# A change to a kernel

A Trainium2 kernel in Tile for eight cores. Each change is traced through the code before it is run; then its result is given, and at the end why.

## The inputs

From the reference program:

~~~python
kernel_name = 'mk_decoder_preln_d1_seqx_r2_2489bd'
~~~

The reference program's inputs, by name, type and shape, before any split over the cores:

~~~text
x: bfloat16 [8, 100, 512]
ctx_1024: bfloat16 [8, 722, 512]
L0_attn_Wi: bfloat16 [512, 512]
L0_attn_bi: bfloat16 [512]
L0_attn_Wg: bfloat16 [512, 512]
L0_attn_bg: bfloat16 [512]
L0_attn_Wo: bfloat16 [512, 512]
L0_attn_bo: bfloat16 [512]
L0_xattn_gamma_media: bfloat16 [512]
L0_xattn_beta_media: bfloat16 [512]
L0_xattn_gamma_lat: bfloat16 [512]
L0_xattn_beta_lat: bfloat16 [512]
L0_xattn_Wq: bfloat16 [512, 1024]
L0_xattn_bq: bfloat16 [1024]
L0_xattn_Wkv: bfloat16 [512, 2048]
L0_xattn_bkv: bfloat16 [2048]
L0_xattn_Wo: bfloat16 [1024, 512]
L0_xattn_bo: bfloat16 [512]
L0_ffn_Wr: bfloat16 [512, 8]
L0_ffn_br: bfloat16 [8]
L0_ffn_W1: bfloat16 [8, 512, 2048]
L0_ffn_W2: bfloat16 [8, 2048, 512]
~~~

## The kernel

This version passes the check below.

~~~python
import numpy as np
import concourse.bass as bass
import concourse.tile as tile
from concourse.libnrt import PhysicalAddress, get_dma_mask_from_physical
from concourse.replica_groups import logical_to_physical_core_id
from concourse import mybir
BF = mybir.dt.bfloat16
F32 = mybir.dt.float32
U32 = mybir.dt.uint32
A = mybir.AluOpType
AF = mybir.ActivationFunctionType
X = mybir.AxisListType.X
ALL = ("core_a", "core_b", "hbm")
EPS = 1e-5
T, D, M, H, DH, FF, E = 100, 512, 722, 8, 128, 2048, 8
CAP = 128
def input_shard_spec():
    return {
        "x": (ALL, None, None),
        "ctx_1024": (ALL, None, None),
        "L0_ffn_W1": (("core_b", "hbm"), None, None),
        "L0_ffn_W2": (("core_b", "hbm"), None, None),
    }
def kernel(tc, ins, outs):
    nc = tc.nc
    bf16 = mybir.dt.np(BF)
    pid = nc.sync.partition_id()
    cb = np.zeros((128, 128 + 128 + 256), np.float32)
    cb[:, 0:128] = np.eye(128)
    cb[:, 128:256] = np.triu(np.ones((128, 128)), 1)
    cb[:, 256:512] = np.arange(1, 257)[None, :]
    t_cb = nc.inline_tensor(cb.astype(bf16), name="const_bf")
    cf = np.zeros((128, 128 + 8 + 16), np.float32)
    cf[:, 0:128] = np.eye(128)
    cf[:, 128:136] = np.arange(8)[None, :]
    cf[:, 136:152] = np.arange(128)[:, None] + 128 * np.arange(16)[None, :]
    t_cf = nc.inline_tensor(cf, name="const_f32")
    own = np.zeros((8, 24), np.float32)
    for c in range(8):
        own[c, 0:2] = 2 * (c % 4), 2 * (c % 4) + 1
        for b in range(8):
            own[c, 2 + b] = b // 4 == c // 4
            own[c, 10 + b] = b // 4 == c // 4 and b < c
    t_own = nc.inline_tensor(own, name="const_own")
    with (
        tc.sbuf_pool(name="w", bufs=1) as wp,
        tc.sbuf_pool(name="s", bufs=1) as sp,
        tc.sbuf_pool(name="rot", bufs=2) as rp,
        tc.psum_pool(name="psb", bufs=2) as psb,
        tc.psum_pool(name="psm", bufs=4) as psm,
    ):
        cnt = [0]
        def big(tag):
            cnt[0] += 1
            return psb.tile([128, 512], F32, name=f"{tag}{cnt[0]}", tag=tag)
        def mm():
            cnt[0] += 1
            return psm.tile([128, 512], F32, name=f"mm{cnt[0]}", tag="mm")
        def mmb():
            cnt[0] += 1
            return psm.tile([128, 1024], BF, name=f"mb{cnt[0]}", tag="mm")
        def W(shape, name, dt=BF):
            return wp.tile(shape, dt, name=name)
        def S(shape, name, dt=F32):
            return sp.tile(shape, dt, name=name)
        early_cm = tc.sbuf_pool(name="early", bufs=1)
        ep = early_cm.__enter__()
        def EW(shape, name, dt=BF):
            return ep.tile(shape, dt, name=name)
        man_cm = tc.manual_schedule(engines={mybir.EngineType.PE, mybir.EngineType.DVE, mybir.EngineType.Activation, mybir.EngineType.SP, mybir.EngineType.Pool})
        man_cm.__enter__()
        def load(dst, src):
            nc.sync.dma_start(out=dst, in_=src)
        def row(n):
            return ins[n][:].unsqueeze(0)
        def cols(n, d0, sz):
            return ins[n][d0:d0 + sz * 128].rearrange("(c p) -> c p", p=128)
        x_sb = S([T, D], "x_sb", BF)
        ctx_sb = EW([128, 6, D], "ctx_sb")
        cbt = W([128, 512], "cbt")
        prow_a = EW([8, 128], "prow_a")
        prow_b = EW([24, 128], "prow_b")
        wv = EW([128, 4, 1024], "wv")
        wgT = EW([128, 4, D], "wgT")
        wiT = EW([128, 4, D], "wiT")
        woT = EW([128, 4, D], "woT")
        wq = EW([128, 4, 1024], "wq")
        wkT = W([128, 8, D], "wkT")
        rows = W([128, 2048], "rows")
        cft = W([128, 152], "cft", F32)
        wr_b = W([128, 4, E], "wr_b")
        br_b = W([128, E], "br_b")
        owt = W([128, 24], "owt", F32)
        wxo = W([128, 8, D], "wxo")
        w1 = W([128, 2, 4, FF], "w1")
        w2 = W([128, 2, 16, D], "w2")
        wkv_d = ins["L0_xattn_Wkv"][:, :].rearrange("(c p) n -> p c n", p=128)
        wz = EW([128, 512], "wz")
        nc.vector.memset(wz[:], 0.0)
        ones = W([128, 128], "ones")
        nc.vector.memset(ones[:], 1.0)
        nc.vector.memset(rows[:], 0.0)
        def small(dst, src):
            nc.gpsimd.dma_start(out=dst, in_=src)
        load(x_sb[:], ins["x"][0, :, :])
        load(ctx_sb[:, 0:3, :], ins["ctx_1024"][0, 0:384, :].rearrange("(c p) d -> p c d", p=128))
        load(cbt[:, 0:128], t_cb[:, 0:128])
        nc.sync.dma_start_transpose(wgT[:], ins["L0_attn_Wg"][:, :])
        load(wv[:, :, 0:512], wkv_d[:, :, 1024:1536])
        nc.sync.dma_start_transpose(wiT[:], ins["L0_attn_Wi"][:, :])
        load(ctx_sb[:, 3:5, :], ins["ctx_1024"][0, 384:640, :].rearrange("(c p) d -> p c d", p=128))
        load(ctx_sb[0:82, 5, :], ins["ctx_1024"][0, 640:722, :])
        load(wv[:, :, 512:1024], wkv_d[:, :, 1536:2048])
        nc.sync.dma_start_transpose(woT[:], ins["L0_attn_Wo"][:, :])
        load(wq[:], ins["L0_xattn_Wq"][:, :].rearrange("(c p) n -> p c n", p=128))
        nc.sync.dma_start_transpose(wkT[:], ins["L0_xattn_Wkv"][:, 0:1024])
        load(cbt[:, 128:512], t_cb[:, 128:512])
        small(prow_a[0:4, :], cols("L0_xattn_gamma_media", 0, 4))
        small(prow_a[4:8, :], cols("L0_xattn_beta_media", 0, 4))
        small(rows[0:1, 0:512], row("L0_attn_bg"))
        small(rows[0:1, 512:1024], row("L0_attn_bi"))
        load(cft[:], t_cf[:, :])
        load(wr_b[:], ins["L0_ffn_Wr"][:, :].rearrange("(c p) n -> p c n", p=128))
        load(br_b[:], row("L0_ffn_br").partition_broadcast(128))
        load(owt[:], t_own[bass.ds(pid, 1), :].partition_broadcast(128))
        load(wxo[:], ins["L0_xattn_Wo"][:, :].rearrange("(c p) n -> p c n", p=128))
        for k in range(2):
            load(w1[:, k, :, :], ins["L0_ffn_W1"][k, :, :].rearrange("(c p) n -> p c n", p=128))
        for k in range(2):
            load(w2[:, k, :, :], ins["L0_ffn_W2"][k, :, :].rearrange("(c p) n -> p c n", p=128))
        idb = cbt[:, 0:128]
        tri = cbt[:, 128:256]
        iota1 = cbt[:, 256:512]
        idf = cft[:, 0:128]
        iota8 = cft[:, 128:136]
        colid = cft[:, 136:152]
        def more_small():
            small(rows[0:1, 1024:1536], row("L0_attn_bo"))
            small(prow_b[0:4, :], cols("L0_xattn_gamma_lat", 0, 4))
            small(prow_b[4:8, :], cols("L0_xattn_beta_lat", 0, 4))
            small(prow_b[8:16, :], cols("L0_xattn_bq", 0, 8))
            small(prow_b[16:24, :], cols("L0_xattn_bkv", 1024, 8))
            small(rows[0:1, 1536:2048], row("L0_xattn_bo"))
        nhalf = W([128, 8], "nhalf", F32)
        nc.gpsimd.memset(nhalf[:], -0.5)
        cmv = S([128, 6, 2], "cmv")
        nc.gpsimd.memset(cmv[:], 1.0)
        cT = W([128, 4, 768], "cT")
        lnT = W([128, 4, 128], "lnT")
        V = W([128, 7, H, 129], "V")
        onesd = W([128, 128], "onesd", F32)
        sende = S([T, 16], "sende", U32)
        def memsets():
            nc.gpsimd.memset(cT[:, :, M:768], 0.0)
            nc.gpsimd.memset(lnT[:, :, T:128], 0.0)
            nc.gpsimd.memset(V[:, :, :, 128:129], 1.0)
            nc.gpsimd.memset(onesd[:], -1.0 / D)
        nc.scalar.preload_act_table(AF.Exp)
        def warm(n):
            pw = mm()
            for _ in range(n):
                nc.tensor.matmul(pw[:], lhsT=ones[:], rhs=wz[:], start=True, stop=True)
        def ln_stats(src, name, k1=1.0, k2=EPS):
            st = S([T, 6], name + "_st")
            mv = S([T, 2], name + "_mv")
            r = S([T, 1], name + "_r")
            nc.vector.bn_stats(st[:], src)
            nc.vector.bn_aggr(mv[:], st[:])
            ve = S([T, 1], name + "_ve")
            nc.vector.tensor_scalar(ve[:], mv[:, 1:2], k1, k2, A.mult, A.add)
            nc.gpsimd.tensor_tensor(r[:], ve[:], nhalf[:T, 0:1], A.pow)
            return mv, r
        def normalize(dst, src, mv, r):
            nc.vector.tensor_scalar(dst, src, mv[:, 0:1], r[:], A.subtract, A.mult)
        cst = S([128, 6, 6], "cst")
        cve = S([128, 6], "cve")
        cr = S([128, 6], "cr")
        cn = EW([128, 6, D], "cn")
        nrow = [128, 128, 128, 128, 128, 82, T]
        def media_bn(j):
            nc.vector.bn_stats(cst[:nrow[j], j, :], ctx_sb[:nrow[j], j, :])
        def media_aggr(j):
            nc.vector.bn_aggr(cmv[:nrow[j], j, :], cst[:nrow[j], j, :])
        def media_rstd(j0, j1):
            nc.vector.tensor_scalar(cve[:, j0:j1].unsqueeze(2), cmv[:, j0:j1, 1:2], EPS, None, A.add)
            nc.gpsimd.tensor_tensor(cr[:, j0:j1], cve[:, j0:j1], nhalf[:, j0:j1], A.pow)
        def media_norm(j0, j1):
            for j in range(j0, j1):
                rr = nrow[j]
                nc.vector.tensor_scalar(cn[:rr, j, :], ctx_sb[:rr, j, :], cmv[:rr, j, 0:1], cr[:rr, j:j + 1], A.subtract, A.mult)
        def media_T(j0, j1):
            c0, c1 = j0 * 128, min(j1 * 128, M)
            w = (j1 - j0) * 128
            cnt[0] += 1
            pts = [psb.tile([128, 1024], BF, name=f"mt{cnt[0]}{t}", tag=t) for t in ("sa", "sb")]
            for c in range(4):
                for j in range(j0, j1):
                    rr = nrow[j]
                    o = c % 2 * w + (j - j0) * 128
                    nc.tensor.transpose(pts[c // 2][:, o:o + rr], cn[:rr, j, c * 128:(c + 1) * 128], idb[:rr, :rr])
            def evac():
                for c in range(4):
                    v = pts[c // 2][:, c % 2 * w:c % 2 * w + c1 - c0]
                    if c < 2:
                        nc.vector.tensor_scalar(cT[:, c, c0:c1], v, gm[:, c:c + 1], bm[:, c:c + 1], A.mult, A.add)
                    else:
                        nc.scalar.activation(cT[:, c, c0:c1], v, AF.Identity, bias=bm[:, c:c + 1], scale=gm[:, c:c + 1])
            return evac
        def transpose_act(src):
            pt = mmb()
            for c in range(4):
                nc.tensor.transpose(pt[:, c * T:(c + 1) * T], src[:, c * 128:(c + 1) * 128], idb[:T, :T])
            return pt
        def vblock(j, n):
            rr = nrow[j]
            p = mm()
            for dc in range(4):
                lh = cT[:, dc, j * 128:j * 128 + rr] if j < 6 else lnT[:, dc, 0:T]
                nc.tensor.matmul(p[:rr, :], lhsT=lh, rhs=wv[:, dc, n * 512:(n + 1) * 512], start=(dc == 0), stop=(dc == 3))
            nc.scalar.copy(V[:rr, j, n * 4:n * 4 + 4, 0:128], p[:rr, :].rearrange("p (h d) -> p h d", h=4))
        xnT = S([128, 4, T], "xnT", BF)
        def proj(wt, bias_off):
            p = mm()
            for c in range(4):
                for dc in range(4):
                    nc.tensor.matmul(p[:, c * T:(c + 1) * T], lhsT=wt[:, dc, c * 128:(c + 1) * 128], rhs=xnT[:, dc, :], start=(dc == 0), stop=False)
                nc.tensor.matmul(p[:, c * T:(c + 1) * T], lhsT=rows[:, bias_off + c * 128:bias_off + (c + 1) * 128], rhs=ones[:, 0:T], start=False, stop=True)
            return p
        pidp = nc.tensor.partition_id()
        half = pidp // 4
        warm(9)
        mv, r = ln_stats(x_sb[:], "lnx")
        media_bn(0)
        xn = S([T, D], "xn", BF)
        normalize(xn[:], x_sb[:], mv, r)
        media_aggr(0)
        media_rstd(0, 1)
        media_bn(1)
        media_aggr(1)
        media_rstd(1, 2)
        memsets()
        pt = transpose_act(xn)
        nc.scalar.copy(xnT[:], pt[:, 0:400].rearrange("p (c t) -> p c t", c=4))
        media_norm(0, 1)
        pa_ = mmb()
        nc.tensor.transpose(pa_[:, 0:8], prow_a[:], idb[:8, :8])
        pcol_a = EW([128, 8], "pcol_a", F32)
        nc.vector.tensor_copy(pcol_a[:], pa_[:, 0:8])
        gm, bm = pcol_a[:, 0:4], pcol_a[:, 4:8]
        media_norm(1, 2)
        media_T(0, 1)()
        pg = proj(wgT, 0)
        media_bn(2)
        media_aggr(2)
        media_rstd(2, 3)
        more_small()
        media_T(1, 2)()
        th = S([128, 400], "th")
        nc.scalar.activation(th[:], pg[:, 0:400], AF.Tanh, scale=0.5)
        gg = S([128, 4, T], "gg")
        nc.vector.tensor_scalar(gg[:].rearrange("p c t -> p (c t)"), th[:], 0.5, 0.5, A.mult, A.add)
        nc.vector.memset(gg[:, :, 0:1], 0.0)
        vblock(0, 0)
        media_norm(2, 3)
        vblock(1, 0)
        media_T(2, 3)()
        pu = proj(wiT, 512)
        for j in range(3, 6):
            media_bn(j)
        for j in range(3, 6):
            media_aggr(j)
        media_rstd(3, 6)
        vblock(2, 0)
        wu = S([128, 400], "wu")
        nc.vector.scalar_tensor_tensor(wu[:], th[:], 1.0, pu[:, 0:400], A.subtract, A.mult)
        hT = S([128, 4, T], "hT", BF)
        nc.vector.tensor_tensor_scan(hT[:].rearrange("p c t -> p (c t)"), gg[:].rearrange("p c t -> p (c t)"), wu[:], 0.0, A.mult, A.add)
        vblock(0, 1)
        vblock(1, 1)
        vblock(2, 1)
        media_norm(3, 6)
        bo2 = rows[:, 1024:1536]
        nc.vector.tensor_scalar(bo2, bo2, -2.0, None, A.mult)
        media_T(3, 6)()
        po1 = mm()
        for c in range(4):
            nc.tensor.matmul(po1[:T, :], lhsT=hT[:, c, :], rhs=woT[:, c, :], start=(c == 0), stop=False)
        nc.tensor.matmul(po1[:T, :], lhsT=ones[:, 0:T], rhs=bo2, start=False, stop=True)
        x1 = S([T, D], "x1")
        nc.vector.scalar_tensor_tensor(x1[:], po1[:T, :], -0.5, x_sb[:], A.mult, A.add)
        vblock(3, 0)
        vblock(4, 0)
        mv, r = ln_stats(x1[:], "ln1", 1.0 + EPS, EPS * EPS)
        pb_ = mmb()
        nc.tensor.transpose(pb_[:, 0:24], prow_b[:], idb[:24, :24])
        vblock(5, 0)
        pcol_b = W([128, 24], "pcol_b", F32)
        nc.vector.tensor_copy(pcol_b[:], pb_[:, 0:24])
        gl, bl, bv = pcol_b[:, 0:4], pcol_b[:, 4:8], pcol_b[:, 16:24]
        bqs = EW([128, 8], "bqs", F32)
        nc.vector.tensor_scalar(bqs[:], pcol_b[:, 8:16], DH ** -0.5, None, A.mult)
        ln = S([T, D], "ln", BF)
        normalize(ln[:], x1[:], mv, r)
        vblock(3, 1)
        ptl = [mmb(), mmb()]
        for c in range(4):
            nc.tensor.transpose(ptl[c // 2][:, c % 2 * T:(c % 2 + 1) * T], ln[:, c * 128:(c + 1) * 128], idb[:T, :T])
        for c in range(4):
            src = ptl[c // 2][:, c % 2 * T:(c % 2 + 1) * T]
            if c < 2:
                nc.vector.tensor_scalar(lnT[:, c, 0:T], src, gl[:, c:c + 1], bl[:, c:c + 1], A.mult, A.add)
            else:
                nc.scalar.activation(lnT[:, c, 0:T], src, AF.Identity, bias=bl[:, c:c + 1], scale=gl[:, c:c + 1])
        vblock(4, 1)
        qT = S([128, H, T], "qT", BF)
        def qhalf(hh):
            p = mm()
            for k in range(4):
                h = hh * 4 + k
                for dc in range(4):
                    nc.tensor.matmul(p[:, k * T:(k + 1) * T], lhsT=wq[:, dc, h * 128:(h + 1) * 128], rhs=lnT[:, dc, 0:T], start=(dc == 0), stop=(dc == 3))
            nc.vector.scalar_tensor_tensor(qT[:, hh * 4:hh * 4 + 4, :], p[:, 0:400].rearrange("p (k t) -> p k t", k=4), DH ** -0.5, bqs[:, hh * 4:hh * 4 + 4].unsqueeze(2).to_broadcast([128, 4, T]), A.mult, A.add)
        us = {}
        def u_head(h):
            p = mm()
            for dc in range(4):
                nc.tensor.matmul(p[:, dc * T:(dc + 1) * T], lhsT=wkT[:, h, dc * 128:(dc + 1) * 128], rhs=qT[:, h, :], start=True, stop=True)
            u = rp.tile([128, 4, T], BF, name=f"u{h}", tag="u", bufs=3)
            nc.vector.tensor_copy(u[:], p[:, 0:400].rearrange("p (c t) -> p c t", c=4))
            us[h] = u
        Ps = {}
        def sim_head(h):
            ps = [big("sa"), big("sb")]
            P = rp.tile([128, 7, T], BF, name=f"P{h}", tag="P", bufs=3)
            for g, (c0, c1) in enumerate(((0, 4), (4, 7))):
                for c in range(c0, c1):
                    for dc in range(4):
                        lh = cT[:, dc, c * 128:(c + 1) * 128] if c < 6 else lnT[:, dc, :]
                        nc.tensor.matmul(ps[g][:, (c - c0) * T:(c - c0 + 1) * T], lhsT=lh, rhs=us[h][:, dc, :], start=(dc == 0), stop=(dc == 3))
                v = ps[g][:, 0:(c1 - c0) * T]
                nc.vector.tensor_scalar(v, v, 60.0, -60.0, A.min, A.max)
                nc.scalar.activation(P[:, c0:c1, :].rearrange("p c t -> p (c t)"), v, AF.Exp)
            Ps[h] = P
        oT = S([128, H, T], "oT", BF)
        rzt = S([T, H], "rzt")
        pvs = {}
        obs = {}
        def av_head(h):
            k = h % 2
            if k == 0:
                pvs[h // 2] = mm()
            pv = pvs[h // 2]
            for c in range(7):
                rr = nrow[c]
                nc.tensor.matmul(pv[:T, k * 129:(k + 1) * 129], lhsT=Ps[h][:rr, c, :], rhs=V[:rr, c, h, :], start=(c == 0), stop=(c == 6))
            if k == 1:
                hp = h // 2
                pvv = pv[:T, 0:258].rearrange("p (k d) -> p k d", k=2)
                rz = rzt[:, hp * 2:hp * 2 + 2].unsqueeze(2)
                nc.vector.reciprocal(rz, pvv[:, :, 128:129])
                ob = rp.tile([T, 2, 128], BF, name=f"ob{hp}", tag="ob", bufs=2)
                nc.vector.tensor_tensor(ob[:], pvv[:, :, 0:128], rz.to_broadcast([T, 2, 128]), A.mult)
                obs[hp] = ob
        def attention_flag():
            okz = S([T, H], "okz")
            nc.gpsimd.tensor_scalar(okz[:], rzt[:], 1e-26, None, A.is_ge)
            okw = S([T, H], "okw")
            nc.gpsimd.tensor_scalar(okw[:], rzt[:], 1e16, None, A.is_le)
            nc.gpsimd.tensor_tensor(okz[:], okz[:], okw[:], A.mult)
            nc.gpsimd.tensor_scalar(sende[:, 8:16], okz[:], -1.0, 1.0, A.mult, A.add)
        def ot_pair(hp):
            pt = mmb()
            for k in range(2):
                nc.tensor.transpose(pt[:, k * T:(k + 1) * T], obs[hp][:, k, :], idb[:T, :T])
            nc.vector.tensor_tensor(oT[:, hp * 2:hp * 2 + 2, :], pt[:, 0:200].rearrange("p (k t) -> p k t", k=2), bv[:, hp * 2:hp * 2 + 2].unsqueeze(2).to_broadcast([128, 2, T]), A.add)
        qhalf(0)
        vblock(5, 1)
        u_head(0)
        qhalf(1)
        u_head(1)
        vblock(6, 0)
        sim_head(0)
        vblock(6, 1)
        x1p = [S([T, D], "x1hi", BF), S([T, D], "x1lo", BF)]
        nc.gpsimd.tensor_copy(x1p[0][:], x1[:])
        nc.gpsimd.tensor_tensor(x1p[1][:], x1[:], x1p[0][:], A.subtract)
        wrf = W([128, 4, E], "wrf", F32)
        nc.gpsimd.tensor_copy(wrf[:], wr_b[:])
        brf = W([128, E], "brf", F32)
        nc.gpsimd.tensor_copy(brf[:], br_b[:])
        wrc = W([128, 4, E], "wrc", F32)
        XS = [slice(0, 128), slice(128, 256), slice(256, 512)]
        allx = [W([T, 8, XS[n].stop - XS[n].start], f"allx{n}") for n in range(3)]
        def allx_chunk(c, b):
            n, o = min(c, 2), (128 if c == 3 else 0)
            return allx[n][:, bass.ds(half * 4 + b, 1), o:o + 128].rearrange("p o d -> p (o d)")
        alle = W([T, 8, 16], "alle", U32)
        cc_cm = tc.collective(replica_groups=[list(range(8))], shared_outs=[a[:] for a in allx] + [alle[:]], sems=4)
        cc = cc_cm.__enter__()
        for h in range(1, 8):
            if h + 1 < 8:
                u_head(h + 1)
            sim_head(h)
            av_head(h - 1)
            if h >= 4 and h % 2 == 0:
                ot_pair(h // 2 - 2)
            if h == 3:
                pidv = nc.vector.partition_id()
            if h == 5:
                pm_ = mm()
                for c in range(4):
                    nc.tensor.matmul(pm_[:, 0:E], lhsT=onesd[:], rhs=wrf[:, c, :], start=(c == 0), stop=(c == 3))
                nc.vector.tensor_tensor(wrc[:], wrf[:], pm_[:, 0:E].unsqueeze(1).to_broadcast([128, 4, E]), A.add)
        px2 = [mm(), mm()]
        C2 = [slice(0, 256), slice(256, 512)]
        def out_proj(n, hs, last=False):
            for h in hs:
                nc.tensor.matmul(px2[n][:T, 0:256], lhsT=oT[:, h, :], rhs=wxo[:, h, C2[n]], start=False, stop=last and h == H - 1)
        for n in range(2):
            nc.tensor.matmul(px2[n][:T, 0:256], lhsT=ones[:, 0:T], rhs=rows[:, 1536 + n * 256:1792 + n * 256], start=True, stop=False)
        for n in range(2):
            for part in x1p:
                nc.tensor.matmul(px2[n][:T, 0:256], lhsT=idb[:T, :T], rhs=part[:, C2[n]], start=False, stop=False)
        ot_pair(2)
        av_head(7)
        attention_flag()
        out_proj(0, range(6))
        ot_pair(3)
        out_proj(1, range(6))
        for n in range(2):
            out_proj(n, range(6, 8), True)
        x2 = S([T, D], "x2")
        st2 = S([T, 2, 6], "st2")
        nc.scalar.copy(x2[:, C2[0]], px2[0][:T, 0:256])
        nc.vector.tensor_copy(x2[:, C2[1]], px2[1][:T, 0:256])
        for n in range(2):
            nc.vector.bn_stats(st2[:, n, :], x2[:, C2[n]])
        mv = S([T, 2], "ln2_mv")
        nc.vector.bn_aggr(mv[:], st2[:])
        ve = S([T, 1], "ln2_ve")
        nc.vector.tensor_scalar(ve[:], mv[:, 1:2], EPS, None, A.add)
        r = S([T, 1], "ln2_r")
        nc.gpsimd.tensor_tensor(r[:], ve[:], nhalf[:T, 0:1], A.pow)
        warm(1)
        ptf = [mm(), mm()]
        for c in range(4):
            nc.tensor.transpose(ptf[c // 2][:, c % 2 * T:(c % 2 + 1) * T], x2[:, c * 128:(c + 1) * 128], idf[:T, :T])
        x3T = S([128, 4, T], "x3T")
        for n in range(2):
            nc.scalar.copy(x3T[:, n * 2:n * 2 + 2, :], ptf[n][:, 0:2 * T].rearrange("p (c t) -> p c t", c=2))
        send = [S([T, XS[n].stop - XS[n].start], f"send{n}", BF) for n in range(3)]
        nmr = S([T, 1], "nmr")
        nc.gpsimd.tensor_scalar(nmr[:], mv[:, 0:1], r[:], -1.0, A.mult, A.mult)
        for n in range(3):
            nc.scalar.activation(send[n][:], x2[:, XS[n]], AF.Identity, bias=nmr[:], scale=r[:])
        inc = [None] * 4
        pr = mm()
        for c in range(4):
            nc.tensor.matmul(pr[:T, 0:E], lhsT=x3T[:, c, :], rhs=wrc[:, c, :], start=(c == 0), stop=(c == 3))
        zc = S([T, E], "zc")
        nc.vector.scalar_tensor_tensor(zc[:], pr[:T, 0:E], r[:], brf[:T], A.mult, A.add)
        nc.vector.tensor_scalar(zc[:], zc[:], 16.6355, None, A.min)
        mx = S([T, 8], "mx")
        nc.vector.max(mx[:], zc[:])
        nc.vector.max_index(sende[:, 0:8], mx[:], zc[:])
        inc[3] = cc.remote_dma_broadcast_einops(alle[:], sende[:], remote_sem=cc.sems[3], repeat="R p f -> S p R f")
        for n in range(3):
            inc[n] = cc.remote_dma_broadcast_einops(allx[n][:], send[n][:], remote_sem=cc.sems[n], repeat="R p f -> S p R f")
        prob = S([T, 1], "prob")
        nc.scalar.activation(prob[:], mx[:, 0:1], AF.Tanh, scale=0.5)
        nc.scalar.preload_act_table(AF.Gelu)
        warm(8)
        cc.wait_inc(cc.sems[3], inc[3], acquire=[alle[:]])
        for n in range(3):
            cc.wait_inc(cc.sems[n], inc[n], acquire=[allx[n][:]])
        cc_cm.__exit__(None, None, None)
        early_cm.__exit__(None, None, None)
        late_cm = tc.sbuf_pool(name="late", bufs=1, reuse_waits="tile")
        lp = late_cm.__enter__()
        def L(shape, name, dt=F32):
            return lp.tile(shape, dt, name=name)
        mo = S([T, 2, 4], "mo", BF)
        al4 = alle[:, bass.ds(pidv // 4 * 4, 4), 0:1].rearrange("p b o -> p o b")
        nc.vector.tensor_tensor(mo[:], al4.to_broadcast([T, 2, 4]), owt[:T, 0:2].unsqueeze(2).to_broadcast([T, 2, 4]), A.is_equal)
        pn = mm()
        for b in range(4):
            nc.tensor.matmul(pn[:, 0:2], lhsT=ones[:T, :], rhs=mo[:, :, b], start=(b == 0), stop=(b == 3))
        pc = mm()
        pcv = pc[:T, 0:8].rearrange("p (k b) -> p k b", k=2)
        nc.tensor.matmul(pcv, lhsT=tri[:T, :T], rhs=mo[:], start=True, stop=False, skip_group_check=True)
        for b in range(3):
            nc.tensor.matmul(pcv[:, :, b + 1:4], lhsT=ones[:T, 0:T], rhs=mo[:, :, b:b + 1].to_broadcast([T, 2, 3 - b]), start=False, stop=(b == 2), skip_group_check=True)
        nk = S([128, 2], "nk", mybir.dt.int32)
        nc.vector.tensor_scalar(nk[:], pn[:, 0:2], 1.0, float(CAP), A.max, A.min)
        key = S([T, 2, 4], "key")
        nc.vector.scalar_tensor_tensor(key[:], pcv, 1.0, mo[:], A.add, A.mult)
        hh_ = L([128, 2, 16, CAP], "hh", BF)
        yT = L([128, 8, CAP], "yT", BF)
        nc.gpsimd.memset(yT[:], 0.0)
        here = L([32, 2], "here", BF)
        nc.gpsimd.memset(here[:], 0.0)
        here_all = L([32, 8, 2], "here_all", BF)
        fall0 = L([T, 8, 256], "fall0", BF)
        fall1 = L([T, 8, 256], "fall1", BF)
        nc.gpsimd.memset(fall0[:], 0.0)
        nc.gpsimd.memset(fall1[:], 0.0)
        Pm = L([T, 4, 2, CAP], "Pm", BF)
        for b in range(4):
            for k in range(2):
                nc.vector.tensor_scalar(Pm[:, b, k, :], iota1[:T, 0:CAP], key[:, k, b:b + 1], None, A.is_equal)
        eid = S([T, 1], "eid")
        nc.vector.tensor_copy(eid[:], sende[:, 0:1])
        nc.vector.tensor_scalar(prob[:], prob[:], 0.5, 0.5, A.mult, A.add)
        me = S([T, E], "me", BF)
        nc.vector.tensor_scalar(me[:], iota8[:T], eid[:], None, A.is_equal)
        pwl = mm()
        for _ in range(3):
            nc.tensor.matmul(pwl[:, 0:512], lhsT=ones[:], rhs=w1[:, 0, 0, 0:512], start=True, stop=True)
        pe_n = [nc.tensor.shape_register(k) for k in range(2)]
        act_n = [nc.scalar.shape_register(k) for k in range(2)]
        act_y = [nc.scalar.shape_register(2 + k) for k in range(2)]
        for k in range(2):
            n_act = nc.values_load(nk[0:1, k:k + 1], engines=[mybir.EngineType.Activation], min_val=1, max_val=CAP, skip_runtime_bounds_check_because="the vector engine clamps the count")
            nc.scalar.move_shape([act_n[k]], [[(1, n_act), (CAP, 4)]])
            nc.scalar.move_shape([act_y[k]], [[(1, n_act)]])
        xg = L([128, 4, 2 * CAP], "xg", BF)
        def pe_count(k):
            n_pe = nc.values_load(nk[0:1, k:k + 1], engines=[mybir.EngineType.PE], min_val=1, max_val=CAP, skip_runtime_bounds_check_because="the vector engine clamps the count")
            nc.tensor.move_shape([pe_n[k]], [[(1, n_pe)]])
        pe_count(0)
        pxg = [[mm()], [mm()], [mm()], [big("sa"), big("sb")]]
        for c, b in [(c, b) for b in range(4) for c in (0, 1)] + [(c, b) for c in (2, 3) for b in range(4)]:
            for k, p in enumerate(pxg[c]):
                kv = slice(0, 2) if len(pxg[c]) == 1 else slice(k, k + 1)
                nc.tensor.matmul(p[:, 0:256 // len(pxg[c])], lhsT=allx_chunk(c, b), rhs=Pm[:, b, kv, :], start=(b == 0), stop=(b == 3))
        nc.vector.tensor_copy(xg[:, 0, :], pxg[0][0][:, 0:256])
        nc.scalar.copy(xg[:, 1, :], pxg[1][0][:, 0:256])
        nc.vector.tensor_copy(xg[:, 2, :], pxg[2][0][:, 0:256])
        nc.scalar.copy(xg[:, 3, 0:CAP], pxg[3][0][:, 0:CAP])
        nc.vector.tensor_copy(xg[:, 3, CAP:], pxg[3][1][:, 0:CAP])
        rt = S([T, 8], "rt")
        nc.vector.tensor_copy(rt[:], alle[:, :, 0:1].rearrange("p b o -> p (b o)"))
        bad = S([T, 8, 8], "bad", BF)
        nc.vector.tensor_copy(bad[:], alle[:, :, 8:16])
        mall = S([T, E, 8], "mall", BF)
        nc.vector.tensor_tensor(mall[:], rt[:].unsqueeze(1).to_broadcast([T, E, 8]), iota8[:T].unsqueeze(2).to_broadcast([T, E, 8]), A.is_equal)
        msel = S([T, E, 8], "msel")
        nc.vector.tensor_tensor(msel[:], mall[:], owt[:T, 10:18].unsqueeze(1).to_broadcast([T, E, 8]), A.mult)
        mred = S([T, E], "mred")
        nc.vector.tensor_reduce(mred[:], msel[:], X, A.add)
        mredb = S([T, E], "mredb", BF)
        nc.vector.tensor_copy(mredb[:], mred[:])
        def ffn1(k, whole):
            for f4 in range(4):
                p = mm()
                for i, dc in [(i, dc) for dc in range(4) for i in range(4)] if k == f4 == 0 else [(i, dc) for i in range(4) for dc in range(4)]:
                    f = f4 * 4 + i
                    o = p[:, i * CAP:(i + 1) * CAP]
                    v = xg[:, dc, k * CAP:(k + 1) * CAP]
                    if not whole:
                        o, v = o.shape_from_register(pe_n[k]), v.shape_from_register(pe_n[k])
                    nc.tensor.matmul(o, lhsT=w1[:, k, dc, f * 128:(f + 1) * 128], rhs=v, start=(dc == 0 and (i == 0 or not k == f4 == 0)), stop=(dc == 3), skip_group_check=(k == f4 == 0))
                o = hh_[:, k, f4 * 4:f4 * 4 + 4, :]
                v = p[:].rearrange("p (k s) -> p k s", k=4)
                if not whole:
                    o, v = o.shape_from_register(act_n[k]), v.shape_from_register(act_n[k])
                nc.scalar.activation(o, v, AF.Gelu)
        ffn1(0, False)
        pe_count(1)
        pf = big("sa")
        nc.tensor.matmul(pf[:, 0:64], lhsT=ones[:T, :], rhs=mall[:].rearrange("p e b -> p (e b)"), start=True, stop=True)
        nc.tensor.matmul(pf[:, 64:128], lhsT=ones[:T, :], rhs=bad[:], start=True, stop=True)
        nload = S([128, 16], "nload")
        nc.vector.tensor_reduce(nload[:], pf[:, 0:64].rearrange("p (g b) -> p g b", b=4), X, A.add)
        nmax = S([128, 2], "nmax")
        nc.vector.tensor_reduce(nmax[:, 0:1], nload[:], X, A.max)
        nc.vector.tensor_reduce(nmax[:, 1:2], pf[:, 64:128], X, A.max)
        nc.vector.tensor_scalar(nmax[:, 0:1], nmax[:, 0:1], CAP + 0.5, None, A.is_gt)
        flagi = S([128, 1], "flagi", mybir.dt.int32)
        nc.vector.tensor_scalar(flagi[:], nmax[:, 1:2], 0.5, nmax[:, 0:1], A.is_gt, A.max)
        pa = big("sb")
        nc.tensor.matmul(pa[:T, 0:E], lhsT=tri[:T, :T], rhs=me[:], start=True, stop=False)
        nc.tensor.matmul(pa[:T, 0:E], lhsT=ones[:T, 0:T], rhs=mredb[:], start=False, stop=True)
        mslot = S([T, E], "mslot")
        nc.vector.tensor_tensor(mslot[:], pa[:T, 0:E], me[:], A.mult)
        slot = S([T, 1], "slot")
        nc.vector.tensor_reduce(slot[:], mslot[:], X, A.add)
        kk = S([T, 1], "kk")
        ok = S([T, 1], "ok")
        nc.vector.tensor_scalar(ok[:], slot[:], float(CAP), None, A.is_lt)
        nc.vector.scalar_tensor_tensor(kk[:], eid[:], float(CAP), slot[:], A.mult, A.add)
        nc.vector.scalar_tensor_tensor(kk[:], kk[:], 1.0, ok[:], A.add, A.mult)
        nc.vector.tensor_scalar(kk[:], kk[:], 1.0, None, A.subtract)
        ffn1(1, False)
        ALLR = [list(range(8))]
        UNITS = [(c, k) for c in range(4) for k in range(2)]
        C4 = [slice(c * 128, (c + 1) * 128) for c in range(4)]
        y_sb = {u: L([128, 128], f"y{u[0]}{u[1]}", BF) for u in UNITS}
        ally = {u: L([128, 4, 128], f"ally{u[0]}{u[1]}", BF) for u in UNITS}
        FC = [slice(0, 256), slice(256, 384), slice(384, 512)]
        fin = [L([T, FC[n].stop - FC[n].start], f"fin{n}", BF) for n in range(3)]
        fall = [fall0[:], fall1[:, :, 0:128], fall1[:, :, 128:256]]
        def phys(arm, rank):
            return logical_to_physical_core_id(arm.logical - arm.logical % 8 + rank, arm.node_id_4)
        def address(arm, rank):
            return PhysicalAddress.from_phys(phys(arm, rank), node_id=arm.node_id_4)
        def engines(arm, rank):
            mask = get_dma_mask_from_physical(int(arm) % 128, phys(arm, rank))
            return [e for e in range(16) if mask >> e & 1]
        with tc.collective(replica_groups=ALLR, shared_outs=[ally[u][:] for u in UNITS] + [fall0[:], fall1[:], here_all[:]], sems=9) as cc:
            told = cc.remote_dma_broadcast_einops(here_all[:], here[:], remote_sem=cc.sems[8], repeat="R p f -> S p R f")
            cc.wait_inc(cc.sems[8], told, acquire=[here_all[:]])
            def sem_of(u):
                return cc.sems[u[0] + u[1] if u[0] == 3 else u[0]]
            def second(u):
                c, k = u
                i = UNITS.index(u)
                p = mm()
                o = p[:, 0:CAP].shape_from_register(pe_n[k])
                for f in range(16):
                    nc.tensor.matmul(o, lhsT=w2[:, k, f, C4[c]], rhs=hh_[:, k, f, :].shape_from_register(pe_n[k]), start=(f == 0), stop=(f == 15))
                nc.scalar.activation(yT[:, i, :].shape_from_register(act_y[k]), p[:, 0:CAP].shape_from_register(act_y[k]), AF.Copy)
            def send_back(u):
                i = UNITS.index(u)
                cnt[0] += 1
                pt = psb.tile([128, 1024], BF, name=f"yt{cnt[0]}", tag=("sa", "sb")[i % 2])
                nc.tensor.transpose(pt[:, 0:128], yT[:, i, :], idb)
                nc.vector.tensor_copy(y_sb[u][:], pt[:, 0:128])
            def send_all():
                for arm in tc.SwitchCoreId([mybir.EngineType.Pool]):
                    me_ = arm.logical % 8
                    ranks = range(me_ // 4 * 4, me_ // 4 * 4 + 4)
                    free = set(range(16))
                    masks = []
                    for r_ in ranks:
                        mine = [e for e in engines(arm, r_) if e in free][:4]
                        assert len(mine) == 4
                        free -= set(mine)
                        masks.append(sum(1 << e for e in mine))
                    for u in UNITS:
                        moves = []
                        for r_, mask in zip(ranks, masks):
                            pa_ = address(arm, r_)
                            moves.append(bass.RemoteDMATransfer(dma_engine_mask=mask, src=bass.Src(y_sb[u][:]), dst=bass.Dst(ally[u][:, me_ % 4, :], rid=pa_.rid, pnc=pa_.pnc, write_sem=sem_of(u).sem)))
                        cc.remote_dma_fused(moves)
                    pa_ = address(arm, 0)
                    for n in range(3):
                        cc.remote_dma(fall[n][:, arm.logical % 8, :], fin[n][:], remote_sem=cc.sems[5 + n], pid=pa_.pnc, routing_id=pa_.rid, dma_engine_mask=sum(1 << e for e in engines(arm, 0)))
                    if arm.logical % 8 == 0:
                        at = {phys(arm, r_): r_ for r_ in range(8)}
                        total = sum(get_dma_mask_from_physical(p_, int(arm) % 128).bit_count() for p_ in at)
                        for n in range(3):
                            cc.wait_inc(cc.sems[5 + n], total, acquire=[fall[n]])
            pz = [None] * 3
            def combine(c):
                n, o = max(0, c - 1), (128 if c == 1 else 0)
                if o == 0:
                    pz[n] = mm()
                if c < 3:
                    cc.wait_inc(cc.sems[c], 32, acquire=[ally[c, 0][:], ally[c, 1][:]])
                for k in range(2):
                    if c == 3:
                        cc.wait_inc(cc.sems[3 + k], 16, acquire=[ally[c, k][:]])
                    for e2 in range(4):
                        nc.tensor.matmul(pz[n][:T, o:o + 128], lhsT=U[:, e2 * 2 + k, :], rhs=ally[c, k][:, e2, :], start=(k == 0 and e2 == 0), stop=(k == 1 and e2 == 3))
            def finish(n):
                w = FC[n].stop - FC[n].start
                nc.vector.scalar_tensor_tensor(fin[n][:], pz[n][:T, 0:w], prob[:], x2[:, FC[n]], A.mult, A.add)
            def store(n):
                if n == 0:
                    nc.sync.dma_start(out=outs[0][:, :, 0:256].rearrange("r p f -> p r f"), in_=fall0[:])
                else:
                    nc.sync.dma_start(out=outs[0][:, :, 256:512].rearrange("r p f -> p r f"), in_=fall1[:])
            for ui, u in enumerate(UNITS):
                second(u)
                if ui == 1:
                    pk = big("sb")
                    nc.tensor.matmul(pk[:, 0:T], lhsT=kk[:].to_broadcast([T, 128]), rhs=idf[:T, :T], start=True, stop=True)
                    kr = S([128, T], "kr")
                    nc.vector.tensor_copy(kr[:], pk[:, 0:T])
                    U = L([128, E, T], "U", BF)
                if ui >= 1:
                    send_back(UNITS[ui - 1])
                    if ui < 5:
                        for i in range(2 * ui - 2, 2 * ui):
                            nc.vector.tensor_scalar(U[:, i, :], kr[:], colid[:, i:i + 1], None, A.is_equal)
            combine(0)
            send_back(UNITS[7])
            for c in range(1, 4):
                combine(c)
                finish(c - 1)
            send_all()
            store(0)
            store(1)
        flag = nc.values_load(flagi[0:1, 0:1], min_val=0, max_val=1)
        with tc.If(flag > 0), tc.sbuf_pool(name="gen", bufs=1) as gp:
            def G(shape, name, dt=F32):
                return gp.tile(shape, dt, name=name)
            ghere = G([32, 8, 2], "ghere", BF)
            nc.gpsimd.tensor_copy(ghere[:], here_all[:])
            gmx = G([T, 3], "gmx")
            gmn = G([T, 1], "gmn")
            gP = G([T, 896], "gP", BF)
            for h in range(H):
                u_head(h)
                ps = [big("sa"), big("sb")]
                pieces = ((0, cT, 0, 512, 0, 0), (1, cT, 512, M, 512, 0), (1, lnT, 0, T, 768, 256))
                for g, src, s0, s1, p0, b0 in pieces:
                    for dc in range(4):
                        nc.tensor.matmul(ps[g][:T, b0:b0 + s1 - s0], lhsT=us[h][:, dc, :], rhs=src[:, dc, s0:s1], start=(dc == 0), stop=(dc == 3))
                for i, (g, src, s0, s1, p0, b0) in enumerate(pieces):
                    nc.vector.tensor_reduce(gmx[:, i:i + 1], ps[g][:T, b0:b0 + s1 - s0], X, A.max)
                nc.vector.tensor_reduce(gmn[:], gmx[:], X, A.max)
                nc.vector.tensor_scalar(gmn[:], gmn[:], -1.0, None, A.mult)
                for g, src, s0, s1, p0, b0 in pieces:
                    nc.scalar.activation(gP[:, p0:p0 + s1 - s0], ps[g][:T, b0:b0 + s1 - s0], AF.Exp, bias=gmn[:])
                pt = mmb()
                for c in range(7):
                    nc.tensor.transpose(pt[:nrow[c], c * T:(c + 1) * T], gP[:, c * 128:c * 128 + nrow[c]], idb[:T, :T])
                P = rp.tile([128, 7, T], BF, name=f"gP{h}", tag="P", bufs=3)
                for c in range(7):
                    nc.vector.tensor_copy(P[:nrow[c], c, :], pt[:nrow[c], c * T:(c + 1) * T])
                Ps[h] = P
                av_head(h)
                if h % 2 == 1:
                    ot_pair(h // 2)
            px = mm()
            nc.tensor.matmul(px[:T, :], lhsT=ones[:, 0:T], rhs=rows[:, 1536:2048], start=True, stop=False)
            nc.tensor.matmul(px[:T, :], lhsT=idf[:T, :T], rhs=x1[:], start=False, stop=False)
            for h in range(H):
                nc.tensor.matmul(px[:T, :], lhsT=oT[:, h, :], rhs=wxo[:, h, :], start=False, stop=(h == H - 1))
            nc.scalar.copy(x2[:], px[:T, :])
            gmv, gr = ln_stats(x2[:], "gln")
            gsend = G([T, D], "gsend", BF)
            normalize(gsend[:], x2[:], gmv, gr)
            ptf = mm()
            for c in range(4):
                nc.tensor.transpose(ptf[:, c * T:(c + 1) * T], x2[:, c * 128:(c + 1) * 128], idf[:T, :T])
            nc.scalar.copy(x3T[:], ptf[:, 0:400].rearrange("p (c t) -> p c t", c=4))
            pr = mm()
            for c in range(4):
                nc.tensor.matmul(pr[:T, 0:E], lhsT=x3T[:, c, :], rhs=wrc[:, c, :], start=(c == 0), stop=(c == 3))
            nc.vector.scalar_tensor_tensor(zc[:], pr[:T, 0:E], gr[:], brf[:T], A.mult, A.add)
            nc.vector.tensor_scalar(zc[:], zc[:], 16.6355, None, A.min)
            nc.vector.max(mx[:], zc[:])
            nc.vector.max_index(sende[:, 0:8], mx[:], zc[:])
            nc.vector.tensor_copy(eid[:], sende[:, 0:1])
            nc.scalar.activation(prob[:], mx[:, 0:1], AF.Tanh, scale=0.5)
            nc.vector.tensor_scalar(prob[:], prob[:], 0.5, 0.5, A.mult, A.add)
            nc.vector.tensor_scalar(me[:], iota8[:T], eid[:], None, A.is_equal)
            with tc.collective(replica_groups=ALLR, shared_outs=[a[:] for a in allx] + [alle[:]], sems=1) as cg:
                n_in = 0
                for n in range(3):
                    n_in += cg.remote_dma_broadcast_einops(allx[n][:], gsend[:, XS[n]], remote_sem=cg.sems[0], repeat="R p f -> S p R f")
                n_in += cg.remote_dma_broadcast_einops(alle[:], sende[:], remote_sem=cg.sems[0], repeat="R p f -> S p R f")
                cg.wait_inc(cg.sems[0], n_in, acquire=[a[:] for a in allx] + [alle[:]])
            al4 = alle[:, bass.ds(pidv // 4 * 4, 4), 0:1].rearrange("p b o -> p o b")
            nc.vector.tensor_tensor(mo[:], al4.to_broadcast([T, 2, 4]), owt[:T, 0:2].unsqueeze(2).to_broadcast([T, 2, 4]), A.is_equal)
            pc = mm()
            pcv = pc[:T, 0:8].rearrange("p (k b) -> p k b", k=2)
            nc.tensor.matmul(pcv, lhsT=tri[:T, :T], rhs=mo[:], start=True, stop=False, skip_group_check=True)
            for b in range(3):
                nc.tensor.matmul(pcv[:, :, b + 1:4], lhsT=ones[:T, 0:T], rhs=mo[:, :, b:b + 1].to_broadcast([T, 2, 3 - b]), start=False, stop=(b == 2), skip_group_check=True)
            gpos = G([T, 2, 4], "gpos")
            nc.vector.tensor_copy(gpos[:], pcv)
            nc.vector.tensor_copy(rt[:], alle[:, :, 0:1].rearrange("p b o -> p (b o)"))
            nc.vector.tensor_tensor(mall[:], rt[:].unsqueeze(1).to_broadcast([T, E, 8]), iota8[:T].unsqueeze(2).to_broadcast([T, E, 8]), A.is_equal)
            nc.vector.tensor_tensor(msel[:], mall[:], owt[:T, 10:18].unsqueeze(1).to_broadcast([T, E, 8]), A.mult)
            nc.vector.tensor_reduce(mred[:], msel[:], X, A.add)
            nc.vector.tensor_copy(mredb[:], mred[:])
            pa = mm()
            nc.tensor.matmul(pa[:T, 0:E], lhsT=tri[:T, :T], rhs=me[:], start=True, stop=False)
            nc.tensor.matmul(pa[:T, 0:E], lhsT=ones[:T, 0:T], rhs=mredb[:], start=False, stop=True)
            nc.vector.tensor_tensor(mslot[:], pa[:T, 0:E], me[:], A.mult)
            nc.vector.tensor_reduce(slot[:], mslot[:], X, A.add)
            gacc = G([T, D], "gacc")
            nc.vector.memset(gacc[:], 0.0)
            gok = G([T, 1], "gok")
            gsl = G([T, 1], "gsl")
            gy = [G([128, D], f"gy{k}", BF) for k in range(2)]
            gally = G([128, 8, D], "gally", BF)
            for rnd in range(4):
                base = float(rnd * CAP)
                nc.vector.tensor_scalar(key[:], gpos[:], 1.0 - base, None, A.add)
                nc.vector.tensor_tensor(key[:], key[:], mo[:], A.mult)
                for b in range(4):
                    for k in range(2):
                        nc.vector.tensor_scalar(Pm[:, b, k, :], iota1[:T, 0:CAP], key[:, k, b:b + 1], None, A.is_equal)
                for c in range(4):
                    p = mm()
                    for b in range(4):
                        nc.tensor.matmul(p[:, 0:256], lhsT=allx_chunk(c, b), rhs=Pm[:, b, :, :], start=(b == 0), stop=(b == 3))
                    nc.vector.tensor_copy(xg[:, c, :], p[:, 0:256])
                for k in range(2):
                    ffn1(k, True)
                    p = mm()
                    for f in range(16):
                        nc.tensor.matmul(p[:], lhsT=hh_[:, k, f, :], rhs=w2[:, k, f, :], start=(f == 0), stop=(f == 15))
                    nc.vector.tensor_copy(gy[k][:], p[:])
                nc.vector.tensor_scalar(gsl[:], slot[:], -base, None, A.add)
                nc.vector.tensor_scalar(ok[:], gsl[:], float(CAP), None, A.is_lt)
                nc.vector.tensor_scalar(gok[:], gsl[:], 0.0, None, A.is_ge)
                nc.vector.tensor_tensor(ok[:], ok[:], gok[:], A.mult)
                nc.vector.scalar_tensor_tensor(kk[:], eid[:], float(CAP), gsl[:], A.mult, A.add)
                nc.vector.scalar_tensor_tensor(kk[:], kk[:], 1.0, ok[:], A.add, A.mult)
                nc.vector.tensor_scalar(kk[:], kk[:], 1.0, None, A.subtract)
                pk = mm()
                nc.tensor.matmul(pk[:, 0:T], lhsT=kk[:].to_broadcast([T, 128]), rhs=idf[:T, :T], start=True, stop=True)
                nc.vector.tensor_copy(kr[:], pk[:, 0:T])
                for i in range(E):
                    nc.vector.tensor_scalar(U[:, i, :], kr[:], colid[:, i:i + 1], None, A.is_equal)
                for k in range(2):
                    with tc.collective(replica_groups=ALLR, shared_outs=[gally[:]], sems=1) as cg:
                        n_in = cg.remote_dma_broadcast_einops(gally[:], gy[k][:], remote_sem=cg.sems[0], repeat="R p f -> S p R f")
                        cg.wait_inc(cg.sems[0], n_in, acquire=[gally[:]])
                    p = mm()
                    for e2 in range(4):
                        nc.tensor.matmul(p[:T, :], lhsT=U[:, e2 * 2 + k, :], rhs=gally[:, bass.ds(half * 4 + e2, 1), :].rearrange("p o d -> p (o d)"), start=(e2 == 0), stop=(e2 == 3))
                    nc.vector.tensor_tensor(gacc[:], gacc[:], p[:T, :], A.add)
            gfin = G([T, D], "gfin", BF)
            nc.vector.scalar_tensor_tensor(gfin[:], gacc[:], prob[:], x2[:], A.mult, A.add)
            with tc.collective(replica_groups=ALLR, shared_outs=[a[:] for a in allx], sems=1) as cg:
                n_in = 0
                for n in range(3):
                    n_in += cg.remote_dma_broadcast_einops(allx[n][:], gfin[:, XS[n]], remote_sem=cg.sems[0], repeat="R p f -> S p R f")
                cg.wait_inc(cg.sems[0], n_in, acquire=[a[:] for a in allx])
            for n in range(3):
                nc.sync.dma_start(out=outs[0][:, :, XS[n]].rearrange("r p f -> p r f"), in_=allx[n][:])
        late_cm.__exit__(None, None, None)
        man_cm.__exit__(None, None, None)
~~~

## The check

Each version is built for the chip and then run in the instruction-level simulator with its race detector on. The run must end, and the outputs must be finite and agree with the reference within bounds. A version can fail by a data race, a semaphore race, a deadlock, NaN or inf, wrong values, a read of memory that it has not written, or a refusal by the build. The simulator fills memory that was never written with NaN and refuses most reads of bytes that still belong to an earlier tile. Tile gives a tile its slot at its first write; tiles of one tag take their slots in the order in which the code first writes them, while other ready work may be reordered; a deadlock over slots is found when the kernel is built. The race detector takes semaphore waits and drains, with what follows from them, as order. Queue order serves between TensorE's matmuls and transposes, except in the row-tile case below; on another engine it does not order a compute instruction's write after an earlier compute instruction's read, whatever the distance. It also counts as data races, when nothing orders them, two engines on one PSUM bank and 32-partition quadrant, reads included; two matmuls from different row tiles of one tiling mode into one bank and quadrant; and two Pool instructions in which different Q7 cores both read or both write the same 16 partitions, the cores being counted from each operand's start partition. A wait on an engine's compute instruction covers its earlier compute instructions. Most reads of SBUF or PSUM bytes last written under another tensor's name are refused, padding included.

## Change 1, to the kernel above

~~~diff
--- before.py
+++ after.py
@@ -528,11 +528,13 @@
             n_pe = nc.values_load(nk[0:1, k:k + 1], engines=[mybir.EngineType.PE], min_val=1, max_val=CAP, skip_runtime_bounds_check_because="the vector engine clamps the count")
             nc.tensor.move_shape([pe_n[k]], [[(1, n_pe)]])
         pe_count(0)
+        pe_count(1)
         pxg = [[mm()], [mm()], [mm()], [big("sa"), big("sb")]]
         for c, b in [(c, b) for b in range(4) for c in (0, 1)] + [(c, b) for c in (2, 3) for b in range(4)]:
-            for k, p in enumerate(pxg[c]):
-                kv = slice(0, 2) if len(pxg[c]) == 1 else slice(k, k + 1)
-                nc.tensor.matmul(p[:, 0:256 // len(pxg[c])], lhsT=allx_chunk(c, b), rhs=Pm[:, b, kv, :], start=(b == 0), stop=(b == 3))
+            for k in range(2):
+                one = len(pxg[c]) == 1
+                o = pxg[c][0][:, k * CAP:(k + 1) * CAP] if one else pxg[c][k][:, 0:CAP]
+                nc.tensor.matmul(o.shape_from_register(pe_n[k]), lhsT=allx_chunk(c, b), rhs=Pm[:, b, k, :].shape_from_register(pe_n[k]), start=(b == 0 and (k == 0 or not one)), stop=(b == 3), skip_group_check=True)
         nc.vector.tensor_copy(xg[:, 0, :], pxg[0][0][:, 0:256])
         nc.scalar.copy(xg[:, 1, :], pxg[1][0][:, 0:256])
         nc.vector.tensor_copy(xg[:, 2, :], pxg[2][0][:, 0:256])
@@ -566,7 +568,6 @@
                     o, v = o.shape_from_register(act_n[k]), v.shape_from_register(act_n[k])
                 nc.scalar.activation(o, v, AF.Gelu)
         ffn1(0, False)
-        pe_count(1)
         pf = big("sa")
         nc.tensor.matmul(pf[:, 0:64], lhsT=ones[:T, :], rhs=mall[:].rearrange("p e b -> p (e b)"), start=True, stop=True)
         nc.tensor.matmul(pf[:, 64:128], lhsT=ones[:T, :], rhs=bad[:], start=True, stop=True)
@@ -588,9 +589,11 @@
         kk = S([T, 1], "kk")
         ok = S([T, 1], "ok")
         nc.vector.tensor_scalar(ok[:], slot[:], float(CAP), None, A.is_lt)
-        nc.vector.scalar_tensor_tensor(kk[:], eid[:], float(CAP), slot[:], A.mult, A.add)
-        nc.vector.scalar_tensor_tensor(kk[:], kk[:], 1.0, ok[:], A.add, A.mult)
-        nc.vector.tensor_scalar(kk[:], kk[:], 1.0, None, A.subtract)
+        kh = S([T, 1], "kh", BF)
+        kl = S([T, 1], "kl", BF)
+        nc.vector.scalar_tensor_tensor(kh[:], eid[:], float(CAP), ok[:], A.mult, A.mult)
+        nc.vector.scalar_tensor_tensor(kk[:], slot[:], 1.0, ok[:], A.add, A.mult)
+        nc.vector.tensor_scalar(kl[:], kk[:], 1.0, None, A.subtract)
         ffn1(1, False)
         ALLR = [list(range(8))]
         UNITS = [(c, k) for c in range(4) for k in range(2)]
@@ -675,7 +678,8 @@
                 second(u)
                 if ui == 1:
                     pk = big("sb")
-                    nc.tensor.matmul(pk[:, 0:T], lhsT=kk[:].to_broadcast([T, 128]), rhs=idf[:T, :T], start=True, stop=True)
+                    for part in (kh, kl):
+                        nc.tensor.matmul(pk[:, 0:T], lhsT=part[:].to_broadcast([T, 128]), rhs=idb[:T, :T], start=(part is kh), stop=(part is kl))
                     kr = S([128, T], "kr")
                     nc.vector.tensor_copy(kr[:], pk[:, 0:T])
                     U = L([128, E, T], "U", BF)
~~~

### Trace

1. The diff, hunk by hunk.
 - Hunk 1a: `pe_count(1)` moves ahead of the gather. It loads `nk[0:1, 1:2]` into a PE register and moves it into `pe_n[1]`.
 - Hunk 1b: the gather into `pxg` (tag "mm" for c = 0..2, tags "sa"/"sb" for c = 3) is now one matmul per (c, b, k). Output and moving operand take their length from `pe_n[k]`, and the `start` rule changes.
 - Hunk 2: the old `pe_count(1)` after `ffn1(0, False)` goes.
 - Hunk 3: `kk` is split into two new BF16 tiles, `kh` and `kl`, in pool "s".
 - Hunk 4: the fp32 matmul into `pk` becomes two bf16 matmuls against `idb`.

2. Hunk 1a. `nk` is written by `nc.vector.tensor_scalar(nk[:], pn[:, 0:2], 1.0, float(CAP), A.max, A.min)`, well above `pe_count(0)`. Both columns are written in that one instruction, so reading column 1 earlier meets written bytes. `pe_n[1]` has no earlier reader. Its first use is now the gather with k = 1, which follows the move in PE program order. This closes, and hunk 2 removes only a now redundant load: `ffn1(1, False)` and `second` still find `pe_n[1]` set.

3. Hunk 1b, accumulation flags. For c = 0 the first trip is b = 0, k = 0, with `start` true. The Trainium skill's PSUM page says that this clears the written-bits over the whole 2 KiB bank for the quadrants written, here all four, since the output has 128 partitions.
 Next, b = 0, k = 1 has `start` false and writes columns 128 to 128+n1-1. Those bits are clear, so it overwrites and sets them. Trips b = 1..3 find set bits and add. No later `start` lands in that bank, because for k = 1 the condition `(k == 0 or not one)` is false.
 For c = 3 each k has a bank of its own, `start` is true at b = 0, and it clears only that bank. The columns are disjoint, so the sums in the written columns are right.

4. Hunk 1b, operands. `allx_chunk(c, b)` is [100, 128] stationary, `Pm[:, b, k, :]` is [100, 128] bf16 cut to n_k, and the output is [128, n_k] fp32 inside one bank. `ffn1` uses the same form of register-cut operand on both sides. The two counts come from the same `pe_n[k]`, so output and moving operand lengths agree. Legal.

5. Which columns are written? The count is `nk[k]`, the number of tokens in four cores' 4 × 100 = 400 that go to one expert, clamped to 1..128. Eight experts share the 400, so the mean is 50.
 With n0 = 50 and n1 = 50 as an example, `pxg[0][0]` is written in columns 0..49 and 128..177. Columns 50..127 and 178..255 receive nothing from any matmul of that tile. Before the change `rhs=Pm[:, b, kv, :]` had 256 columns, and zero columns of `Pm` wrote real zeros there.

6. Who reads those columns? `nc.vector.tensor_copy(xg[:, 0, :], pxg[0][0][:, 0:256])` reads all 256 at a fixed shape, as do `nc.scalar.copy(xg[:, 1, :], pxg[1][0][:, 0:256])` and the copy for c = 2. For c = 3, `pxg[3][0][:, 0:CAP]` and `pxg[3][1][:, 0:CAP]` are read at 128 columns. None carries `shape_from_register`.
 Could a memset have filled the banks first? No line writes `pxg` other than the gather.

7. What lies in the unwritten columns? Tag "mm" has four slots. In order of first write the later tiles are `ptf[0]`, `ptf[1]`, `pr`, the tile of `warm(8)`, `pn`, `pc`, `pwl`, then `pxg[0][0]`, `pxg[1][0]`, `pxg[2][0]`.
 Counting round four slots, `pxg[0][0]` follows the `warm(8)` tile, which was written over all 512 columns under its own name. `pxg[1][0]` follows `pn` and `pxg[2][0]` follows `pc`; whatever the exact slot, each has earlier owners. For c = 3 the "sa" and "sb" banks were last held by the sim tiles of the attention heads.
 Clearing the written-bits does not touch data: the PSUM page says that bytes the matmul does not write keep their old contents. The copy therefore reads bytes last written under another tensor's name, which the check refuses.

8. Could every count be 128, so that the gap vanishes? Each core has two experts, and the four cores of one half cover all eight. Eight counts of 128 would need 1024 tokens out of 400, so most counts lie below 128. Some core has a gap on every input.
 Would the extra columns matter downstream? `ffn1(k, False)` reads `xg` only through `pe_n[k]`, so the values would be unused there, and the conditional block rewrites `xg`. That makes the numbers harmless, but the copy itself still performs the read. The finding stands.

9. Hunk 3. `kh` = eid · 128 · ok, a multiple of 128 up to 896, exact in bf16. `kk` = (slot + 1) · ok and `kl` = `kk` - 1. With ok = 1, `kl` is 0..127, exact. With ok = 0, `kh` is 0 and `kl` is -1, whose sum -1 matches no `colid`, as before. `eid`, `slot` and `ok` are written above these lines. `kk` is written before `kl` reads it, and the conditional block writes its own `kk` before its own `pk`. Closes.

10. Hunk 4. `part[:].to_broadcast([T, 128])` is bf16 with a zero column step, and the moving operand `idb[:T, :T]` is bf16, so the dtypes match. `start` on `kh` and `stop` on `kl` make one accumulation group in `pk`, which no other group shares. Products by an identity are exact in fp32. `kr` reads columns 0..T-1, all written. Closes.

11. Weighing. The registers, the accumulation flags and the bf16 split hold. The gather now writes only n_k columns per half while five evacuations still read fixed widths of 256 or 128. This does not depend on schedule, and it is met at the first evacuation, before `ffn1` starts. No build rule seen here forbids the forms used, so the failure is forecast in the simulator, as a read of PSUM bytes that still carry an earlier tile's data.

Verdict before the run: it reads memory that it has not written, or goes out of bounds (chance of passing: 4 in 100).

### Result

The version was refused by the build.

~~~text
AssertionError: this matmul with shape_from_register operands is refused. Verified on hardware, with 128 partitions in rhs and in out at tile_position (0, 0): bf16 without a perf_mode; fp8 DoubleRow / DoubleRowSwInterleave without is_transpose. Got perf_mode=None, rhs dtype bfloat16, 100 partitions in rhs and 128 in out at (0, 0), is_transpose=false on TRN2
~~~

## Trying a fix

The build refuses a bf16 matmul with register shapes because its moving operand has 100 partitions, while `out` has the required 128. `ffn1` has 128 on both sides. The gather's `Pm[:, b, k, :]` has T = 100 partitions, as has `allx_chunk(c, b)`; the new `nc.tensor.matmul(o.shape_from_register(pe_n[k]), ...)` set this off. A repair must extend the contraction to 128 with zeros on both operands, while peers still send 100 rows. Restoring the fixed-width gather would drop the cut. Behind this stands a second slip: the five evacuations read columns at and above the count, which no matmul of those tiles writes. They need the same counts. `act_y[k]` already serves such a PSUM copy in `second`, so ScalarE takes them.

~~~diff
--- before.py
+++ after.py
@@ -391,5 +391,7 @@
         wrc = W([128, 4, E], "wrc", F32)
         XS = [slice(0, 128), slice(128, 256), slice(256, 512)]
-        allx = [W([T, 8, XS[n].stop - XS[n].start], f"allx{n}") for n in range(3)]
+        allx = [W([128, 8, XS[n].stop - XS[n].start], f"allx{n}") for n in range(3)]
+        for n in range(3):
+            nc.vector.memset(allx[n][96:128, :, :], 0.0)
         def allx_chunk(c, b):
             n, o = min(c, 2), (128 if c == 3 else 0)
@@ -466,5 +468,5 @@
         inc[3] = cc.remote_dma_broadcast_einops(alle[:], sende[:], remote_sem=cc.sems[3], repeat="R p f -> S p R f")
         for n in range(3):
-            inc[n] = cc.remote_dma_broadcast_einops(allx[n][:], send[n][:], remote_sem=cc.sems[n], repeat="R p f -> S p R f")
+            inc[n] = cc.remote_dma_broadcast_einops(allx[n][:T], send[n][:], remote_sem=cc.sems[n], repeat="R p f -> S p R f")
         prob = S([T, 1], "prob")
         nc.scalar.activation(prob[:], mx[:, 0:1], AF.Tanh, scale=0.5)
@@ -505,8 +507,9 @@
         nc.gpsimd.memset(fall0[:], 0.0)
         nc.gpsimd.memset(fall1[:], 0.0)
-        Pm = L([T, 4, 2, CAP], "Pm", BF)
+        Pm = L([128, 4, 2, CAP], "Pm", BF)
+        nc.vector.memset(Pm[96:128, :, :, :], 0.0)
         for b in range(4):
             for k in range(2):
-                nc.vector.tensor_scalar(Pm[:, b, k, :], iota1[:T, 0:CAP], key[:, k, b:b + 1], None, A.is_equal)
+                nc.vector.tensor_scalar(Pm[:T, b, k, :], iota1[:T, 0:CAP], key[:, k, b:b + 1], None, A.is_equal)
         eid = S([T, 1], "eid")
         nc.vector.tensor_copy(eid[:], sende[:, 0:1])
@@ -536,9 +539,8 @@
                 o = pxg[c][0][:, k * CAP:(k + 1) * CAP] if one else pxg[c][k][:, 0:CAP]
                 nc.tensor.matmul(o.shape_from_register(pe_n[k]), lhsT=allx_chunk(c, b), rhs=Pm[:, b, k, :].shape_from_register(pe_n[k]), start=(b == 0 and (k == 0 or not one)), stop=(b == 3), skip_group_check=True)
-        nc.vector.tensor_copy(xg[:, 0, :], pxg[0][0][:, 0:256])
-        nc.scalar.copy(xg[:, 1, :], pxg[1][0][:, 0:256])
-        nc.vector.tensor_copy(xg[:, 2, :], pxg[2][0][:, 0:256])
-        nc.scalar.copy(xg[:, 3, 0:CAP], pxg[3][0][:, 0:CAP])
-        nc.vector.tensor_copy(xg[:, 3, CAP:], pxg[3][1][:, 0:CAP])
+        for c in range(4):
+            for k in range(2):
+                v = pxg[c][0][:, k * CAP:(k + 1) * CAP] if len(pxg[c]) == 1 else pxg[c][k][:, 0:CAP]
+                nc.scalar.activation(xg[:, c, k * CAP:(k + 1) * CAP].shape_from_register(act_y[k]), v.shape_from_register(act_y[k]), AF.Copy)
         rt = S([T, 8], "rt")
         nc.vector.tensor_copy(rt[:], alle[:, :, 0:1].rearrange("p b o -> p (b o)"))
@@ -756,5 +758,5 @@
                 n_in = 0
                 for n in range(3):
-                    n_in += cg.remote_dma_broadcast_einops(allx[n][:], gsend[:, XS[n]], remote_sem=cg.sems[0], repeat="R p f -> S p R f")
+                    n_in += cg.remote_dma_broadcast_einops(allx[n][:T], gsend[:, XS[n]], remote_sem=cg.sems[0], repeat="R p f -> S p R f")
                 n_in += cg.remote_dma_broadcast_einops(alle[:], sende[:], remote_sem=cg.sems[0], repeat="R p f -> S p R f")
                 cg.wait_inc(cg.sems[0], n_in, acquire=[a[:] for a in allx] + [alle[:]])
@@ -790,5 +792,5 @@
                 for b in range(4):
                     for k in range(2):
-                        nc.vector.tensor_scalar(Pm[:, b, k, :], iota1[:T, 0:CAP], key[:, k, b:b + 1], None, A.is_equal)
+                        nc.vector.tensor_scalar(Pm[:T, b, k, :], iota1[:T, 0:CAP], key[:, k, b:b + 1], None, A.is_equal)
                 for c in range(4):
                     p = mm()
@@ -827,8 +829,8 @@
                 n_in = 0
                 for n in range(3):
-                    n_in += cg.remote_dma_broadcast_einops(allx[n][:], gfin[:, XS[n]], remote_sem=cg.sems[0], repeat="R p f -> S p R f")
+                    n_in += cg.remote_dma_broadcast_einops(allx[n][:T], gfin[:, XS[n]], remote_sem=cg.sems[0], repeat="R p f -> S p R f")
                 cg.wait_inc(cg.sems[0], n_in, acquire=[a[:] for a in allx])
             for n in range(3):
-                nc.sync.dma_start(out=outs[0][:, :, XS[n]].rearrange("r p f -> p r f"), in_=allx[n][:])
+                nc.sync.dma_start(out=outs[0][:, :, XS[n]].rearrange("r p f -> p r f"), in_=allx[n][:T])
         late_cm.__exit__(None, None, None)
         man_cm.__exit__(None, None, None)
~~~

Both gather operands now have 128 partitions, and rows 100 to 127 add zero times zero. The fills precede the collective, so peers' rows 96 to 99 should land after them. Each copy reads only columns that its matmuls wrote, and `ffn1` reads no more. Bytes per partition do not grow. The risks are a broadcast into part of a shared buffer, and a register shape beside the register offset of `allx_chunk`. A pass is more likely than not. Chance of passing: 72 in 100.

The patched version passed the check.

The run confirms that the padded gather builds and that the register-cut copies pass; the patched version was not run on a chip. It cures the fault for the check and keeps the cut gather and the bf16 split. It gives up the split of the copies between two engines: five become eight, all on ScalarE. The try's words "zeros on both operands" ask for more than the sums need: zeros in one operand's added rows and written, finite values in the other's would add nothing either. No run tested a hunk alone, and the result does not show whether the conditional block's edited lines executed.

## Why change 1 failed

The deciding rule stands in the build's message: register-shaped matmul operands are accepted only in forms verified on hardware, with 128 partitions in both rhs and out. Before the change the gather had fixed shapes and did not fall under it. The register-shaped matmuls in `ffn1` and `second` were protected by `xg` and `hh_`, both allocated with 128 partitions.

On a chip. The build refuses this version, so no program exists and nothing reaches a chip.

The trace in hindsight. Step 4 went wrong. It set down "`allx_chunk(c, b)` is [100, 128] stationary, `Pm[:, b, k, :]` is [100, 128] bf16" and ended "Legal", because `ffn1` "uses the same form of register-cut operand on both sides". That likeness was assumed: the printed code shows the difference in partitions, though the exact rule stands only in the message.

Step 11 repeated it with "No build rule seen here forbids the forms used". Its forecast of a failure in the simulator, and the verdict drawn from it, therefore named the wrong kind of failure: the build refused the version first.

The reads found in steps 5 to 8 are a second fault by the check's stated rule, not run, since the build stopped first. The patched version lacks it, because its copies take their length from the same counts as the gather. Step 7 counts a four-slot rotation but leaves the exact slots open, which that finding does not need.

To carry over. When a fixed-shape matmul is given register-shaped operands, compare the partition counts of rhs and out, and also the dtype, `perf_mode` and tile position, with those of the register-shaped matmuls that already build: here the builder accepts bf16 only without a `perf_mode`, at tile position (0, 0) and with 128 partitions in both.
